# A change to a kernel

A Trainium2 kernel in raw Bass. Each change is traced through the code before it is run; then its result is given, and at the end why.

## The inputs

From the reference program:

~~~python
kernel_name = 'mk_perceiver_d1_seqx_r4_75c85e'
~~~

The reference program's inputs, by name, type and shape:

~~~text
x: float32 [2, 64, 256]
ctx_1024: float32 [2, 1024, 256]
L0_xattn_Wq: float32 [256, 256]
L0_xattn_Wk: float32 [256, 256]
L0_xattn_Wv: float32 [256, 256]
L0_xattn_gru_wih: float32 [768, 256]
L0_xattn_gru_whh: float32 [768, 256]
L0_xattn_gru_bih: float32 [768]
L0_xattn_gru_bhh: float32 [768]
L0_xattn_slot_norm_w: float32 [256]
L0_xattn_input_norm_w: float32 [256]
L0_ffn_Wg: float32 [256, 8]
L0_ffn_bg: float32 [8]
L0_ffn_W1: float32 [8, 256, 1024]
L0_ffn_b1: float32 [8, 1024]
L0_ffn_W2: float32 [8, 1024, 256]
L0_ffn_b2: float32 [8, 256]
L0_ffn_gamma: float32 [256]
L0_ffn_beta: float32 [256]
~~~

## The kernel

This version passes the check below. Parts that the changes do not touch are left out, as marked.

~~~python
from contextlib import ExitStack
import concourse.bass as bass
from concourse import mybir
F32 = mybir.dt.float32
I32 = mybir.dt.int32
U32 = mybir.dt.uint32
ALU = mybir.AluOpType
ACT = mybir.ActivationFunctionType
AX_X = mybir.AxisListType.X
P = 128
RSQRT_SEED = 1597463007.0
PI = 3.1415927410125732
class Steps:
    def __init__(self, sem):
        self.sem, self.base, self.local, self.turn, self.per_turn = sem, 0, 0, None, 0
# ... lines 16 to 24 left out
        self.base, self.local, self.turn, self.per_turn = self.base + self.local, 0, turn, per_turn
    def leave(self, turns):
        assert self.local == self.per_turn, (self.local, self.per_turn)
        self.base, self.local, self.turn = self.base + turns * self.per_turn, 0, None
def perceiver_layer(nc, x, ctx, attn_w, gru_w, expert_w, cols, rows, b2, out):
    B, M, D = ctx.shape
    T = x.shape[0]
    K = T // B
    C = D // P
    E = expert_w.shape[0]
    MT = M // P
    FC = (expert_w.shape[2] // (2 * C)) // P
    FF = FC * P
    G = 3 * C
    TURNS = 3
    HEADS = 16
    DK = D // HEADS
    RMS_EPS, SUM_EPS, LN_EPS, GATE_EPS = 1e-6, 1e-6, 1e-5, 1e-8
    SCALE = float(D) ** -0.5
    assert T == P and B == 2 and C == 2
    W_SLOT, W_IN = 0, C
    B_IH = 2 * C
    B_HH = B_IH + G
    B1 = B_HH + G
    WG = B1 + E * FC
    NCOLS = WG + C * E
    R_IN, R_BG, R_GAMMA, R_BETA = 0, D, D + E, 2 * D + E
    NROWS = 3 * D + E
    assert cols.shape[1] == NCOLS and rows.shape[1] == NROWS
    with ExitStack() as stack:
        def sb(name, shape, dt=F32):
# ... lines 56 to 62 stand in the diff
                n = 1
                for k in shape[1:]:
                    n *= k
                assert at[0] + n <= area.shape[1]
                view = area[:, at[0]:at[0] + n]
                at[0] += n
                if len(shape) == 3:
                    view = view.rearrange("p (a b) -> p a b", a=shape[1])
# ... lines 71 to 77 stand in the diff
        w_qk = sb("w_qk", [P, C, D])
        w_vi = sb("w_vi", [P, C, G * P])
        colv = sb("colv", [P, NCOLS])
        rowv = sb("rowv", [P, NROWS])
        b2s = sb("b2s", [E, D])
        xs = sb("xs", [P, D])
        xn = sb("xn", [P, D])
        ident = sb("ident", [P, P])
        ones = sb("ones", [P, P])
# ... lines 87 to 107 stand in the diff
        ms_v = sb("ms_v", [P, MT])
        ms_y = sb("ms_y", [P, MT])
        ms_a = sb("ms_a", [P, MT])
        r_ctx = sb("r_ctx", [P, B, MT])
        st6 = sb("st6", [P, 6])
        mv = sb("mv", [P, 2])
        s_v = sb("s_v", [P, 1])
# ... lines 115 to 121 stand in the diff
        ang = later([P, P])
        mixw = later([P, P])
        row_sum = sb("row_sum", [P, 1])
        row_inv = sb("row_inv", [P, 1])
        x2 = later([P, D])
        xf_t = later([P, C, T])
        gl = later([P, E])
        g8 = later([P, 8])
        gneg = later([P, 1])
        gsum = later([P, 1])
        ginv = later([P, 1])
        gtop = later([P, 8])
        gix = sb("gix", [P, 8], U32)
        gixf = later([P, 8])
        iota = sb("iota", [P, E])
        pick = later([P, 2, E])
        cw = later([P, E])
        cw_t = sb("cw_t", [E, P])
        h_t = later([P, 4, T])
        acc = later([P, D])
        fin = later([P, D])
        x_in, cols_in, rows_in, b2_in = sem("x_in"), sem("cols_in"), sem("rows_in"), sem("b2_in")
        aw_in, gw_in = sem("aw_in"), sem("gw_in")
        ctx_in = [sem(f"ctx_in{b}") for b in range(B)]
        expert_in = [sem(f"expert_in{e}") for e in range(E)]
        out_done = sem("out_done")
        pool_step, consts_ready = sem("pool_step"), sem("consts_ready")
        vec_step = sem("vec_step")
        ln_ready = sem("ln_ready")
        ctx_sq = sem("ctx_sq")
        r_ready = sem("r_ready")
        ctx_n_act, ctx_n_vec = sem("ctx_n_act"), sem("ctx_n_vec")
        pair_t = sem("pair_t")
        pair_act, pair_vec = sem("pair_act"), sem("pair_vec")
# ... lines 156 to 177 stand in the diff
            sem("ang_ready"), sem("sin_ready"), sem("sin2_ready"), sem("mix_exp"), sem("mix_ready"))
        mixed = sem("mixed")
        xf_ready = sem("xf_ready")
        gate_raw, gate_ready, gate_exp, cw_ready, cw_turned, cw_t_ready, bias2 = (
            sem("gate_raw"), sem("gate_ready"), sem("gate_exp"), sem("cw_ready"), sem("cw_turned"),
            sem("cw_t_ready"), sem("bias2"))
# ... lines 184 to 201 stand in the diff
        def pair_act_count(j):
            return j // 2 + 1
        def pair_vec_count(j):
            return (j + 1) // 2
        block = stack.enter_context(nc.Block())
        @block.sync
# ... lines 208 to 217 stand in the diff
                sp.dma_start(w1w2[:, e, :], expert_w[e]).then_inc(expert_in[e], 16)
            sp.wait_ge(fin_ready, 1)
            sp.dma_start(out[:, :], fin[:, :]).then_inc(out_done, 16)
            sp.wait_ge(out_done, 16)
        @block.gpsimd
        def _(pool):
            def diagonal(m, base):
                return pool.affine_select(out=m[:, :], in_=m[:, :], compare_op=ALU.not_equal, fill=1.0,
                                          base=base, pattern=[[-1, P]], channel_multiplier=1)
            pool.memset(ident[:, :], 0.0).then_inc(pool_step, 1)
# ... lines 228 to 245 stand in the diff
                act.wait_ge(ctx_in[b], 16)
                for t in range(1, MT, 2):
                    last = act.activation(squares_at(b, t), context_tile(b, t), ACT.Square,
                                          accum_out=ms[:, b, t:t + 1])
# ... lines 250 to 274 stand in the diff
            act.activation(mixw[:, :], mixw[:, :], ACT.Exp).then_inc(mix_exp, 1)
            act.wait_ge(gate_ready, 1)
            act.activation(gl[:, :], gl[:, :], ACT.Exp, bias=gneg[:, 0:1], accum_out=gsum[:, 0:1])\
               .then_inc(gate_exp, 1)
            for n in range(E * FC):
                act.wait_ge(hidden, n + 1)
                if n >= 4:
                    act.wait_ge(down_done, n - 3)
                act.activation(h_t[:, n % 4, :], bank[n % 4][:, 0:T], ACT.Gelu,
                               bias=colv[:, B1 + n:B1 + n + 1]).then_inc(gelu_done, 1)
        @block.tensor
        def _(pe):
# ... lines 287 to 293 stand in the diff
                for c in range(C):
                    last = pe.matmul(bank[7][:, i * D:(i + 1) * D], aw[:, 0, c, i * P:(i + 1) * P],
                                     aw[:, 1, c, :], start=(c == 0), stop=(c == C - 1))
            last.then_inc(w_qk_done, 1)
            def turn_pair(j):
                b, t = divmod(2 * j, MT)
                pe.wait_ge(ctx_n_vec, b * MT // 2 + t // 2 + 1)
                pe.wait_ge(ctx_n_act, b * MT // 2 + t // 2 + 1)
                if j >= 3:
                    if (j - 3) % 2:
                        pe.wait_ge(pair_vec, pair_vec_count(j - 3))
                    else:
                        pe.wait_ge(pair_act, pair_act_count(j - 3))
                for c in range(C):
                    for k in range(2):
                        o = (2 * c + k) * P
                        last = pe.transpose(bank[pair_banks[j % 3]][:, o:o + P],
                                            ctx_n[:, b, t + k, c * P:(c + 1) * P], ident[:, :])
                last.then_inc(pair_t, 1)
            for j in range(PAIRS // 2):
# ... lines 314 to 321 stand in the diff
            last.then_inc(w_vi_done, 1)
            for j in range(PAIRS // 2, PAIRS):
                turn_pair(j)
# ... lines 325 to 385 stand in the diff
            pe.wait_ge(consts_ready, CONSTS)
            pe.wait_ge(red_ready, 1)
            pe.matmul(bank[7][0:DK, 0:P], red[:, :], same_slot[:, :], start=True, stop=True).then_inc(m_raw, 1)
            pe.wait_ge(m_ready, 1)
            pe.matmul(bank[7][:, P:2 * P], m_t[:, :], m_t[:, :], start=True, stop=True).then_inc(ang_raw, 1)
            pe.wait_ge(mix_ready, 1)
            pe.matmul(bank[6][:, 0:D], mixw[:, :], xn[:, :], start=True, stop=True).then_inc(mixed, 1)
            pe.wait_ge(ln_ready, 3)
            for c in range(C):
                last = pe.transpose(bank[7][:, c * T:(c + 1) * T], xn[:, c * P:(c + 1) * P], ident[:, :])
            last.then_inc(x_t, 1)
            pe.wait_ge(xf_ready, 1)
            for c in range(C):
                last = pe.matmul(bank[6][:, 0:E], xf_t[:, c, :], colv[:, WG + c * E:WG + (c + 1) * E],
                                 start=(c == 0), stop=(c == C - 1))
            last.then_inc(gate_raw, 1)
            def up(n):
                e, f = divmod(n, FC)
                if f == 0:
                    pe.wait_ge(expert_in[e], 16)
                if n >= 4:
                    pe.wait_ge(gelu_done, n - 3)
                for c in range(C):
                    last = pe.matmul(bank[n % 4][:, 0:T], w1w2[:, e, c * FF + f * P:c * FF + (f + 1) * P],
                                     xf_t[:, c, :], start=(c == 0), stop=(c == C - 1))
                last.then_inc(hidden, 1)
            def down(n):
                e, f = divmod(n, FC)
# ... lines 414 to 416 left out
                o = C * FF + f * D
                last = pe.matmul(bank[4 + e % 2][:, 0:D], h_t[:, n % 4, :], w1w2[:, e, o:o + D],
                                 start=(f == 0), stop=(f == FC - 1))
                last.then_inc(down_done, 1)
            LAG = 2
            for n in range(E * FC + LAG):
# ... lines 423 to 426 left out
                if n == 6:
                    pe.wait_ge(cw_ready, 1)
                    pe.transpose(bank[7][0:E, 256:256 + P], cw[:, :], ident[:, :]).then_inc(cw_turned, 1)
                if n == 8:
                    pe.wait_ge(cw_t_ready, 1)
                    pe.wait_ge(b2_in, 16)
                    pe.matmul(bank[6][:, 256:256 + D], cw_t[:, :], b2s[:, :], start=True, stop=True)\
                      .then_inc(bias2, 1)
        @block.vector
        def _(dve):
            steps = Steps(vec_step)
            def step(instruction):
                dve.wait_ge(vec_step, steps.count(steps.after(instruction)))
            def rsqrt(mean, scale, eps, v, y, a, result):
                step(dve.tensor_scalar(v, mean, scale, eps, ALU.mult, ALU.add))
                step(dve.tensor_scalar(y.bitcast(I32), v.bitcast(I32), -0.5, RSQRT_SEED, ALU.mult, ALU.add))
                for last in (False, False, True):
                    step(dve.tensor_tensor(a, y, y, ALU.mult))
                    step(dve.scalar_tensor_tensor(out=a, in0=a, scalar=-0.5, in1=v, op0=ALU.mult, op1=ALU.mult))
                    step(dve.scalar_tensor_tensor(out=result if last else y, in0=a, scalar=1.5, in1=y,
                                                  op0=ALU.add, op1=ALU.mult))
            def layernorm_stats(src):
                step(dve.bn_stats(st6[:, :], src))
                step(dve.bn_aggr(mv[:, :], st6[:, :]))
                rsqrt(mv[:, 1:2], 1.0, LN_EPS, s_v[:, :], s_y[:, :], s_a[:, :], rstd[:, :])
            def layernorm(dst, src):
                layernorm_stats(src)
                return dve.tensor_scalar(dst, src, mv[:, 0:1], rstd[:, 0:1], ALU.subtract, ALU.mult)
# ... lines 455 to 466 stand in the diff
                    last = dve.tensor_tensor_reduce(squares_at(b, t), context_tile(b, t), context_tile(b, t), 1.0, 0.0,
                                                    ALU.mult, ALU.add, ms[:, b, t:t + 1])
                step(last)
                dve.wait_ge(ctx_sq, b + 1)
                rsqrt(ms[:, b, :], 1.0 / D, RMS_EPS, ms_v[:, :], ms_y[:, :], ms_a[:, :], ms_a[:, :])
# ... lines 472 to 478 stand in the diff
                    dve.wait_ge(rows_in, 16)
                    for i in range(C):
                        last = dve.scalar_tensor_tensor(
                            out=w_qk[:, i, :], in0=bank[7][:, i * D:(i + 1) * D],
                            scalar=colv[:, W_SLOT + i:W_SLOT + i + 1], in1=rowv[:, R_IN:R_IN + D],
                            op0=ALU.mult, op1=ALU.mult)
# ... lines 485 to 563 stand in the diff
            step(layernorm(xn[:, :], x1[:, :]))
            dve.tensor_reduce(red[:, :], xn[:, :].rearrange("p (h k) -> p k h", h=HEADS), AX_X, ALU.add)\
               .then_inc(red_ready, 1)
            dve.wait_ge(m_raw, 1)
            dve.tensor_scalar(m_t[:, :], bank[7][0:DK, 0:P], 1.0 / (B * HEADS), None, ALU.mult).then_inc(m_ready, 1)
            dve.wait_ge(ang_raw, 1)
            dve.tensor_scalar(ang[:, :], bank[7][:, P:2 * P], PI, -PI, ALU.min, ALU.max).then_inc(ang_ready, 1)
            dve.wait_ge(sin_ready, 1)
            dve.tensor_tensor(mixw[:, :], ang[:, :], ang[:, :], ALU.mult).then_inc(sin2_ready, 1)
            dve.wait_ge(consts_ready, CONSTS)
            dve.wait_ge(mix_exp, 1)
            dve.tensor_tensor_reduce(mixw[:, :], mixw[:, :], same_batch[:, :], 1.0, 0.0, ALU.mult, ALU.add,
                                     row_sum[:, :]).then_inc(mix_ready, 1)
            dve.wait_ge(mix_ready, 1)
            step(dve.reciprocal(row_inv[:, :], row_sum[:, :]))
            dve.wait_ge(mixed, 1)
            step(dve.scalar_tensor_tensor(out=x2[:, :], in0=bank[6][:, 0:D], scalar=row_inv[:, 0:1],
                                          in1=x1[:, :], op0=ALU.mult, op1=ALU.add))
            layernorm(xn[:, :], x2[:, :]).then_inc(ln_ready, 2)
            dve.wait_ge(x_t, 2)
            dve.tensor_copy(xf_t[:, :, :], bank[7][:, 0:C * T].rearrange("p (c k) -> p c k", c=C))\
               .then_inc(xf_ready, 1)
            dve.wait_ge(gate_raw, 1)
            step(dve.tensor_tensor(gl[:, :], bank[6][:, 0:E], rowv[:, R_BG:R_BG + E], ALU.add))
            dve.tensor_reduce(gneg[:, :], gl[:, :], AX_X, ALU.max, negate=True).then_inc(gate_ready, 1)
            dve.wait_ge(gate_exp, 1)
            step(dve.reciprocal(ginv[:, :], gsum[:, :]))
            step(dve.tensor_scalar(gl[:, :], gl[:, :], ginv[:, 0:1], None, ALU.mult))
            step(dve.max(g8[:, :], gl[:, :]))
            step(dve.max_index(gix[:, :], g8[:, :], gl[:, :]))
            step(dve.tensor_copy(gixf[:, :], gix[:, :]))
            step(dve.tensor_scalar(gtop[:, 0:1], g8[:, 0:1], g8[:, 1:2], GATE_EPS, ALU.add, ALU.add))
            step(dve.reciprocal(gtop[:, 1:2], gtop[:, 0:1]))
            step(dve.tensor_scalar(gtop[:, 2:4], g8[:, 0:2], gtop[:, 1:2], None, ALU.mult))
            for i in range(2):
                step(dve.tensor_scalar(pick[:, i, :], iota[:, :], gixf[:, i:i + 1], gtop[:, 2 + i:3 + i],
                                       ALU.is_equal, ALU.mult))
            dve.tensor_tensor(cw[:, :], pick[:, 0, :], pick[:, 1, :], ALU.add).then_inc(cw_ready, 1)
            dve.wait_ge(cw_turned, 1)
            dve.tensor_copy(cw_t[:, :], bank[7][0:E, 256:256 + P]).then_inc(cw_t_ready, 1)
            dve.wait_ge(bias2, 1)
            step(dve.tensor_copy(acc[:, :], bank[6][:, 256:256 + D]))
            dve.wait_ge(cw_ready, 1)
            for e in range(E):
                dve.wait_ge(down_done, FC * (e + 1))
                dve.scalar_tensor_tensor(out=acc[:, :], in0=bank[4 + e % 2][:, 0:D], scalar=cw[:, e:e + 1],
                                         in1=acc[:, :], op0=ALU.mult, op1=ALU.add).then_inc(y_folded, 1)
                dve.wait_ge(y_folded, e + 1)
            step(layernorm(acc[:, :], acc[:, :]))
# ... lines 613 to 619 stand in the diff
    from concourse.bass_utils import run_bass_kernel_spmd
    a = {k: np.asarray(v) for k, v in inputs.items()}
    B, K, D = a["x"].shape
    C = D // P
    E = a["L0_ffn_Wg"].shape[1]
    FF = a["L0_ffn_W1"].shape[2]
    def chunked(w):
        return w.reshape(-1, P, w.shape[-1]).transpose(1, 0, 2)
    def column(v):
        return v.reshape(-1, P).T
    x = a["x"].reshape(B * K, D)
    attn_w = np.stack([chunked(a[f"L0_xattn_W{n}"]) for n in "qkv"], axis=1)
    gru_w = np.stack([chunked(a[f"L0_xattn_gru_w{n}h"].T) for n in "ih"], axis=1)
    w1 = a["L0_ffn_W1"].reshape(E, C, P, FF).transpose(0, 2, 1, 3).reshape(E, P, C * FF)
    w2 = a["L0_ffn_W2"].reshape(E, FF // P, P, D).transpose(0, 2, 1, 3).reshape(E, P, C * FF)
    expert_w = np.concatenate([w1, w2], axis=2)
    cols = np.concatenate(
        [column(a["L0_xattn_slot_norm_w"]), column(a["L0_xattn_input_norm_w"]), column(a["L0_xattn_gru_bih"]),
         column(a["L0_xattn_gru_bhh"]), column(a["L0_ffn_b1"].reshape(-1)),
         chunked(a["L0_ffn_Wg"]).reshape(P, C * E)], axis=1)
    rows = np.concatenate([a["L0_xattn_input_norm_w"], a["L0_ffn_bg"], a["L0_ffn_gamma"], a["L0_ffn_beta"]])[None]
    arrays = {"in_x": x, "in_ctx": a["ctx_1024"], "in_attn_w": attn_w, "in_gru_w": gru_w,
              "in_expert_w": expert_w, "in_cols": cols, "in_rows": rows, "in_b2": a["L0_ffn_b2"]}
    arrays = {k: np.ascontiguousarray(v) for k, v in arrays.items()}
    nc = bacc.Bacc("TRN2", target_bir_lowering=False, num_devices=1)
    args = [nc.dram_tensor(n, v.shape, mybir.dt.from_np(v.dtype), kind="ExternalInput").ap()
            for n, v in arrays.items()]
# ... lines 647 to 649 left out
    return r.results[0]["out"].reshape(B, K, D)
~~~

## The check

Each version is built for the chip and then run in the instruction-level simulator with its race detector on. The run must end, and the outputs must be finite and agree with the reference within bounds. A version can fail by a data race, a semaphore race, a deadlock, NaN or inf, wrong values, a read of memory that it has not written, or a refusal by the build. The simulator fills memory that was never written with NaN and refuses most reads of bytes that still belong to an earlier tile. The race detector takes semaphore waits and drains, with what follows from them, as order. Queue order serves between TensorE's matmuls and transposes, except in the row-tile case below; on another engine it does not order a compute instruction's write after an earlier compute instruction's read, whatever the distance. It also counts as data races, when nothing orders them, two engines on one PSUM bank and 32-partition quadrant, reads included; two matmuls from different row tiles of one tiling mode into one bank and quadrant; and two Pool instructions in which different Q7 cores both read or both write the same 16 partitions, the cores being counted from each operand's start partition. A wait on an engine's compute instruction covers its earlier compute instructions. Most reads of SBUF or PSUM bytes last written under another tensor's name are refused, padding included.

## Change 1, to the kernel above

~~~diff
--- before.py
+++ after.py
@@ -56,7 +56,15 @@
             return stack.enter_context(nc.sbuf_tensor(name, shape, dt))
         def sem(name):
             return stack.enter_context(nc.semaphore(name))
-        bank = [stack.enter_context(nc.psum_tensor(f"bank{i}", [P, 512], F32)) for i in range(8)]
+        bank = [None] * 8
+        scores_ps = stack.enter_context(nc.psum_tensor("scores_ps", [P, B, MT, T], F32))
+        gates_ps = stack.enter_context(nc.psum_tensor("gates_ps", [P, 4 * C, T], F32))
+        for i in range(4):
+            bank[i] = scores_ps[:, i // 2, (i % 2) * MT // 2:(i % 2 + 1) * MT // 2, :].rearrange("p t k -> p (t k)")
+        for i in range(2):
+            bank[4 + i] = gates_ps[:, i * 2 * C:(i + 1) * 2 * C, :].rearrange("p g k -> p (g k)")
+        for i in (6, 7):
+            bank[i] = stack.enter_context(nc.psum_tensor(f"bank{i}", [P, 512], F32))[:, :]
         def inside(area):
             at = [0]
             def place(shape):
@@ -71,7 +79,7 @@
                 return view
             return place
         w1w2 = sb("w1w2", [P, E, 2 * C * FF])
-        ctx_n = sb("ctx_n", [P, B, MT, D])
+        ctx_n = sb("ctx_n", [P, B, MT, D + 1])
         ctx_t = sb("ctx_t", [P, C, B * M])
         aw = sb("aw", [P, 3, C, D])
         gw = sb("gw", [P, 2, C, G * P])
@@ -87,21 +95,24 @@
         same_batch = sb("same_batch", [P, P])
         same_slot = sb("same_slot", [P, P])
         slots = sb("slots", [P, C, T])
-        sq = [sb(f"sq{b}", [P, C, K]) for b in range(B)]
-        q_t = [sb(f"q_t{b}", [P, C, K]) for b in range(B)]
-        attn = [sb(f"attn{b}", [P, MT, K]) for b in range(B)]
-        mx = [sb(f"mx{b}", [P, MT]) for b in range(B)]
-        den = [sb(f"den{b}", [P, MT]) for b in range(B)]
-        u_t = [sb(f"u_t{b}", [P, C, K]) for b in range(B)]
-        rs_v = [sb(f"rs_v{b}", [P, K]) for b in range(B)]
-        rs_y = [sb(f"rs_y{b}", [P, K]) for b in range(B)]
-        rs_a = [sb(f"rs_a{b}", [P, K]) for b in range(B)]
-        gru_tile = inside(aw[:, :, :, :].rearrange("p w c d -> p (w c d)"))
-        rz = [gru_tile([P, 2 * C, K]) for b in range(B)]
-        hh = [gru_tile([P, C, K]) for b in range(B)]
-        hq = [gru_tile([P, C, K]) for b in range(B)]
-        nn = [gru_tile([P, C, K]) for b in range(B)]
-        n2 = [gru_tile([P, C, K]) for b in range(B)]
+        attn = sb("attn", [P, B, MT, K])
+        mx = sb("mx", [P, B, MT])
+        den = sb("den", [P, B, MT])
+        loop_tile = inside(aw[:, :, :, :].rearrange("p w c d -> p (w c d)"))
+        sq = loop_tile([P, C, T])
+        q_t = loop_tile([P, C, T])
+        rz = loop_tile([P, 2 * C, T])
+        hh = loop_tile([P, C, T])
+        hq = loop_tile([P, C, T])
+        nn = sb("nn", [P, C, T])
+        zh = sb("zh", [P, C, T])
+        u_n = sb("u_n", [P, D])
+        u_t = sb("u_t", [P, C, T])
+        rs_v = sb("rs_v", [P, T])
+        rs_y = sb("rs_y", [P, T])
+        rs_a = sb("rs_a", [P, T])
+        c_v = sb("c_v", [P, 1])
+        c_inv = sb("c_inv", [P, 1])
         b_rz = sb("b_rz", [P, 2 * C])
         b_hn = sb("b_hn", [P, C])
         ms = sb("ms", [P, B, MT])
@@ -115,7 +126,7 @@
         s_y = sb("s_y", [P, 1])
         s_a = sb("s_a", [P, 1])
         rstd = sb("rstd", [P, 1])
-        later = inside(ctx_n[:, :, :, :].rearrange("p b t d -> p (b t d)"))
+        later = inside(ctx_t[:, :, :].rearrange("p c m -> p (c m)"))
         x1 = later([P, D])
         red = later([P, DK])
         m_t = sb("m_t", [DK, P])
@@ -156,22 +167,24 @@
         x_t = sem("x_t")
         w_qk_done, w_vi_done = sem("w_qk_done"), sem("w_vi_done")
         w_out = sem("w_out")
-        slots_ready = [sem(f"slots_ready{b}") for b in range(B)]
-        sq_ready = [sem(f"sq_ready{b}") for b in range(B)]
-        q_raw = [sem(f"q_raw{b}") for b in range(B)]
-        gh_ready = [sem(f"gh_ready{b}") for b in range(B)]
-        q_ready = [sem(f"q_ready{b}") for b in range(B)]
-        scores_ready = [sem(f"scores_ready{b}") for b in range(B)]
-        shifted = [sem(f"shifted{b}") for b in range(B)]
-        exp_ready = [sem(f"exp_ready{b}") for b in range(B)]
-        attn_ready = [sem(f"attn_ready{b}") for b in range(B)]
-        u_raw = [sem(f"u_raw{b}") for b in range(B)]
-        u_ready = [sem(f"u_ready{b}") for b in range(B)]
-        gx_ready = [sem(f"gx_ready{b}") for b in range(B)]
-        rz_pre = [sem(f"rz_pre{b}") for b in range(B)]
-        rz_ready = [sem(f"rz_ready{b}") for b in range(B)]
-        n_pre = [sem(f"n_pre{b}") for b in range(B)]
-        n_ready = [sem(f"n_ready{b}") for b in range(B)]
+        slots_ready = sem("slots_ready")
+        sq_ready = sem("sq_ready")
+        q_raw = sem("q_raw")
+        gh_ready = sem("gh_ready")
+        q_ready = sem("q_ready")
+        scores_ready = sem("scores_ready")
+        shifted = sem("shifted")
+        exp_ready = sem("exp_ready")
+        attn_ready = sem("attn_ready")
+        u_raw = sem("u_raw")
+        u_n_ready = sem("u_n_ready")
+        u_turned = sem("u_turned")
+        u_ready = sem("u_ready")
+        gx_ready = sem("gx_ready")
+        r_gate = sem("r_gate")
+        z_gate = sem("z_gate")
+        n_pre = sem("n_pre")
+        n_ready = sem("n_ready")
         slots_back = sem("slots_back")
         red_ready, m_raw, m_ready, ang_raw = sem("red_ready"), sem("m_raw"), sem("m_ready"), sem("ang_raw")
         ang_ready, sin_ready, sin2_ready, mix_exp, mix_ready = (
@@ -184,18 +197,19 @@
         hidden, gelu_done, down_done, y_ready, y_folded = (
             sem("hidden"), sem("gelu_done"), sem("down_done"), sem("y_ready"), sem("y_folded"))
         fin_ready = sem("fin_ready")
-        scores = [bank[b][:, :].rearrange("p (t k) -> p t k", t=MT) for b in range(B)]
-        gates = [bank[2 + b][:, :].rearrange("p (g k) -> p g k", k=K) for b in range(B)]
-        misc = [bank[4 + b] for b in range(B)]
-        q_ps = [misc[b][:, 0:C * K].rearrange("p (c k) -> p c k", c=C) for b in range(B)]
-        ssq_ps = [misc[b][:, C * K:(C + 1) * K] for b in range(B)]
-        u_ps = [misc[b][:, (C + 1) * K:(2 * C + 1) * K].rearrange("p (c k) -> p c k", c=C) for b in range(B)]
-        sum_ps = [misc[b][:, (2 * C + 1) * K:(2 * C + 2) * K] for b in range(B)]
-        pair_banks = [0, 1, 6]
+        q_ps = bank[6][:, 0:C * T].rearrange("p (c k) -> p c k", c=C)
+        ssq_ps = bank[6][:, C * T:(C + 1) * T]
+        u_ps = bank[7][:, 0:D + 1]
+        GROUPS = 4
+        GT = B * MT // GROUPS
+        def group(tile, g):
+            b, half = divmod(g, GROUPS // B)
+            return tile[:, b, half * GT:(half + 1) * GT]
+        pair_banks = [0, 1, 2]
         PAIRS = B * MT // 2
         HN, XN = 2 * C, 3 * C
         def context_tile(b, t):
-            return ctx_n[:, b, t, :].rearrange("p (c m) -> p c m", c=C)
+            return ctx_n[:, b, t, 0:D].rearrange("p (c m) -> p c m", c=C)
         def squares_at(b, t):
             o = (b * MT + t) * P
             return ctx_t[:, :, o:o + P]
@@ -208,10 +222,10 @@
         def _(sp):
             sp.dma_start(xs[:, :], x[:, :]).then_inc(x_in, 16)
             sp.dma_start(colv[:, :], cols[:, :]).then_inc(cols_in, 16)
-            sp.dma_start(ctx_n[:, 0, :, :], ctx[0].rearrange("(p t) d -> p t d", t=MT)).then_inc(ctx_in[0], 16)
+            sp.dma_start(ctx_n[:, 0, :, 0:D], ctx[0].rearrange("(p t) d -> p t d", t=MT)).then_inc(ctx_in[0], 16)
             sp.dma_start(aw[:, :, :, :], attn_w[:, :, :, :]).then_inc(aw_in, 16)
             sp.dma_start(rowv[:, :], rows.to_broadcast([P, NROWS])).then_inc(rows_in, 16)
-            sp.dma_start(ctx_n[:, 1, :, :], ctx[1].rearrange("(p t) d -> p t d", t=MT)).then_inc(ctx_in[1], 16)
+            sp.dma_start(ctx_n[:, 1, :, 0:D], ctx[1].rearrange("(p t) d -> p t d", t=MT)).then_inc(ctx_in[1], 16)
             sp.dma_start(gw[:, :, :, :], gru_w[:, :, :, :]).then_inc(gw_in, 16)
             sp.dma_start(b2s[:, :], b2[:, :]).then_inc(b2_in, 16)
             for e in range(E):
@@ -228,18 +242,19 @@
             pool.wait_ge(pool_step, 1)
             diagonal(ident, 0).then_inc(consts_ready, 1)
             pool.memset(ones[:, :], 1.0).then_inc(consts_ready, 1)
+            pool.memset(ctx_n[:, :, :, D:D + 1], 1.0).then_inc(consts_ready, 1)
             pool.memset(same_batch[:, :], 0.0).then_inc(pool_step, 1)
             pool.memset(same_slot[:, :], 0.0).then_inc(pool_step, 1)
             pool.wait_ge(pool_step, 3)
             for b in range(B):
                 pool.memset(same_batch[b * K:(b + 1) * K, b * K:(b + 1) * K], 1.0).then_inc(consts_ready, 1)
-            pool.wait_ge(consts_ready, 2 + B)
+            pool.wait_ge(consts_ready, 3 + B)
             for i, base in enumerate((0, K, -K)):
                 diagonal(same_slot, base).then_inc(pool_step, 1)
                 pool.wait_ge(pool_step, 4 + i)
             pool.iota(iota[:, :], pattern=[[1, E]], base=0, channel_multiplier=0,
                       allow_small_or_imprecise_dtypes=True).then_inc(consts_ready, 1)
-        CONSTS = 2 + B + 1
+        CONSTS = 3 + B + 1
         @block.scalar
         def _(act):
             for b in range(B):
@@ -250,25 +265,28 @@
                 last.then_inc(ctx_sq, 1)
                 act.wait_ge(r_ready, b + 1)
                 for t in range(1, MT, 2):
-                    act.activation(ctx_n[:, b, t, :], ctx_n[:, b, t, :], ACT.Copy,
+                    act.activation(ctx_n[:, b, t, 0:D], ctx_n[:, b, t, 0:D], ACT.Copy,
                                    scale=r_ctx[:, b, t:t + 1]).then_inc(ctx_n_act, 1)
                 for j in range(b * MT // 2, (b + 1) * MT // 2, 2):
                     act.wait_ge(pair_t, j + 1)
-                    src = bank[pair_banks[j % 3]][:, :].rearrange("p (c m) -> p c m", c=C)
+                    src = bank[pair_banks[j % 3]].rearrange("p (c m) -> p c m", c=C)
                     act.activation(ctx_t[:, :, j * 2 * P:(j + 1) * 2 * P], src, ACT.Copy).then_inc(pair_act, 1)
             with act.Fori(0, TURNS) as turn:
-                for b in range(B):
-                    act.wait_ge(slots_ready[b], turn + 1)
-                    act.activation(sq[b][:, :, :], slots[:, :, b * K:(b + 1) * K], ACT.Square)\
-                       .then_inc(sq_ready[b], 1)
-                for b in range(B):
-                    act.wait_ge(shifted[b], turn + 1)
-                    act.activation(attn[b][:, :, :], attn[b][:, :, :], ACT.Exp).then_inc(exp_ready[b], 1)
-                for b in range(B):
-                    act.wait_ge(rz_pre[b], turn + 1)
-                    act.activation(rz[b][:, :, :], rz[b][:, :, :], ACT.Tanh, scale=0.5).then_inc(rz_ready[b], 1)
-                    act.wait_ge(n_pre[b], turn + 1)
-                    act.activation(nn[b][:, :, :], nn[b][:, :, :], ACT.Tanh).then_inc(n_ready[b], 1)
+                act.wait_ge(slots_ready, turn + 1)
+                act.activation(sq[:, :, :], slots[:, :, :], ACT.Square).then_inc(sq_ready, 1)
+                for g in range(GROUPS):
+                    act.wait_ge(shifted, turn * GROUPS + (g + 1))
+                    act.activation(group(attn, g), group(attn, g), ACT.Exp).then_inc(exp_ready, 1)
+                act.wait_ge(gx_ready, turn * 3 + 1)
+                for g in range(C):
+                    last = act.activation(rz[:, g, :], gates_ps[:, g, :], ACT.Tanh, scale=0.5, bias=b_rz[:, g:g + 1])
+                last.then_inc(r_gate, 1)
+                act.wait_ge(gx_ready, turn * 3 + 3)
+                for g in range(C, 2 * C):
+                    last = act.activation(rz[:, g, :], gates_ps[:, g, :], ACT.Tanh, scale=0.5, bias=b_rz[:, g:g + 1])
+                last.then_inc(z_gate, 1)
+                act.wait_ge(n_pre, turn + 1)
+                act.activation(nn[:, :, :], nn[:, :, :], ACT.Tanh).then_inc(n_ready, 1)
             act.wait_ge(ang_ready, 1)
             act.activation(ang[:, :], ang[:, :], ACT.Sin, scale=0.5).then_inc(sin_ready, 1)
             act.wait_ge(sin2_ready, 1)
@@ -287,7 +305,7 @@
             pe.wait_ge(consts_ready, 2)
             pe.wait_ge(ln_ready, 1)
             for c in range(C):
-                last = pe.transpose(bank[4][:, c * T:(c + 1) * T], xn[:, c * P:(c + 1) * P], ident[:, :])
+                last = pe.transpose(bank[6][:, c * T:(c + 1) * T], xn[:, c * P:(c + 1) * P], ident[:, :])
             last.then_inc(x_t, 1)
             pe.wait_ge(aw_in, 16)
             for i in range(C):
@@ -314,8 +332,8 @@
                 turn_pair(j)
             pe.wait_ge(gw_in, 16)
             for i in range(C):
-                for dst, g0, g1 in ((bank[2 + i][:, :], 0, 2 * C * P),
-                                    (bank[5][:, i * C * P:(i + 1) * C * P], 2 * C * P, G * P)):
+                for dst, g0, g1 in ((bank[4 + i], 0, 2 * C * P),
+                                    (bank[3][:, i * C * P:(i + 1) * C * P], 2 * C * P, G * P)):
                     for c in range(C):
                         last = pe.matmul(dst, aw[:, 2, c, i * P:(i + 1) * P], gw[:, 0, c, g0:g1],
                                          start=(c == 0), stop=(c == C - 1))
@@ -325,61 +343,51 @@
             pe.wait_ge(w_out, 2)
             pe.wait_ge(pair_act, PAIRS // 2)
             pe.wait_ge(pair_vec, PAIRS // 2)
-            def query(b, turn):
-                pe.wait_ge(slots_ready[b], turn + 1)
+            with pe.Fori(0, TURNS) as turn:
+                pe.wait_ge(slots_ready, turn + 1)
                 for i in range(C):
                     for c in range(C):
-                        pe.matmul(q_ps[b][:, i, :], w_qk[:, c, i * P:(i + 1) * P],
-                                  slots[:, c, b * K:(b + 1) * K], start=(c == 0), stop=(c == C - 1))
-                pe.wait_ge(sq_ready[b], turn + 1)
+                        pe.matmul(q_ps[:, i, :], w_qk[:, c, i * P:(i + 1) * P], slots[:, c, :],
+                                  start=(c == 0), stop=(c == C - 1))
+                pe.wait_ge(sq_ready, turn + 1)
                 for c in range(C):
-                    last = pe.matmul(ssq_ps[b], ones[:, :], sq[b][:, c, :], start=(c == 0), stop=(c == C - 1))
-                last.then_inc(q_raw[b], 1)
-            def hidden_gates(b):
+                    last = pe.matmul(ssq_ps, ones[:, :], sq[:, c, :], start=(c == 0), stop=(c == C - 1))
+                last.then_inc(q_raw, 1)
                 for g in range(G):
                     for c in range(C):
-                        last = pe.matmul(gates[b][:, g, :], gw[:, 1, c, g * P:(g + 1) * P],
-                                         slots[:, c, b * K:(b + 1) * K],
-                                         start=(g == 0 and c == 0), stop=False, skip_group_check=True)
-                last.then_inc(gh_ready[b], 1)
-            def score(b, turn):
-                pe.wait_ge(q_ready[b], turn + 1)
-                for t in range(MT):
-                    for c in range(C):
-                        o = (b * MT + t) * P
-                        last = pe.matmul(scores[b][:, t, :], ctx_t[:, c, o:o + P], q_t[b][:, c, :],
-                                         start=(c == 0), stop=(c == C - 1))
-                last.then_inc(scores_ready[b], 1)
-            def update(b, turn):
-                pe.wait_ge(attn_ready[b], turn + 1)
-                for t in range(MT):
-                    pe.matmul(sum_ps[b], ones[:, :], attn[b][:, t, :], start=(t == 0), stop=(t == MT - 1))
-                for i in range(C):
-                    for t in range(MT):
-                        last = pe.matmul(u_ps[b][:, i, :], ctx_n[:, b, t, i * P:(i + 1) * P],
-                                         attn[b][:, t, :], start=(t == 0), stop=(t == MT - 1))
-                last.then_inc(u_raw[b], 1)
-            def input_gates(b, turn):
-                pe.wait_ge(u_ready[b], turn + 1)
-                for g in range(G):
-                    dst = g if g < 2 * C else XN + g - 2 * C
-                    for c in range(C):
-                        last = pe.matmul(gates[b][:, dst, :], w_vi[:, c, g * P:(g + 1) * P], u_t[b][:, c, :],
-                                         start=False, stop=(g == G - 1 and c == C - 1), skip_group_check=True)
-                last.then_inc(gx_ready[b], 1)
-            with pe.Fori(0, TURNS) as turn:
-                query(0, turn)
-                hidden_gates(0)
-                score(0, turn)
-                query(1, turn)
-                hidden_gates(1)
-                score(1, turn)
-                update(0, turn)
-                input_gates(0, turn)
-                update(1, turn)
-                input_gates(1, turn)
-            for b in range(B):
-                pe.wait_ge(slots_ready[b], TURNS + 1)
+                        last = pe.matmul(gates_ps[:, g, :], gw[:, 1, c, g * P:(g + 1) * P], slots[:, c, :],
+                                         start=(g in (0, 2 * C) and c == 0), stop=False, skip_group_check=True)
+                last.then_inc(gh_ready, 1)
+                pe.wait_ge(q_ready, turn + 1)
+                for g in range(GROUPS):
+                    for k in range(GT):
+                        b, t = divmod(g * GT + k, MT)
+                        for c in range(C):
+                            o = (b * MT + t) * P
+                            last = pe.matmul(scores_ps[:, b, t, :], ctx_t[:, c, o:o + P], q_t[:, c, :],
+                                             start=(c == 0), stop=(c == C - 1))
+                    last.then_inc(scores_ready, 1)
+                for g in range(GROUPS):
+                    pe.wait_ge(attn_ready, turn * GROUPS + (g + 1))
+                    for k in range(GT):
+                        b, t = divmod(g * GT + k, MT)
+                        last = pe.matmul(u_ps[b * K:(b + 1) * K, :], attn[:, b, t, :], ctx_n[:, b, t, :],
+                                         start=(t == 0), stop=(t == MT - 1))
+                last.then_inc(u_raw, 1)
+                pe.wait_ge(u_n_ready, turn + 1)
+                for c in range(C):
+                    last = pe.transpose(q_ps[:, c, :], u_n[:, c * P:(c + 1) * P], ident[:, :])
+                last.then_inc(u_turned, 1)
+                pe.wait_ge(u_ready, turn + 1)
+                for gate in (0, 2, 1):
+                    for i in range(C):
+                        g = gate * C + i
+                        dst = XN + i if gate == 2 else g
+                        for c in range(C):
+                            last = pe.matmul(gates_ps[:, dst, :], w_vi[:, c, g * P:(g + 1) * P], u_t[:, c, :],
+                                             start=False, stop=(c == C - 1), skip_group_check=True)
+                    last.then_inc(gx_ready, 1)
+            pe.wait_ge(slots_ready, TURNS + 1)
             for c in range(C):
                 last = pe.transpose(bank[6][:, c * P:(c + 1) * P], slots[:, c, :], ident[:, :])
             last.then_inc(slots_back, 1)
@@ -455,12 +463,11 @@
             dve.wait_ge(x_in, 16)
             layernorm(xn[:, :], xs[:, :]).then_inc(ln_ready, 1)
             dve.wait_ge(cols_in, 16)
-            dve.tensor_tensor(b_rz[:, :], colv[:, B_IH:B_IH + 2 * C], colv[:, B_HH:B_HH + 2 * C], ALU.add)
+            step(dve.tensor_tensor(b_rz[:, :], colv[:, B_IH:B_IH + 2 * C], colv[:, B_HH:B_HH + 2 * C], ALU.add))
+            dve.tensor_scalar(b_rz[:, :], b_rz[:, :], 0.5, None, ALU.mult)
             dve.tensor_scalar(b_hn[:, :], colv[:, B_HH + 2 * C:B_HH + G], 0.5, None, ALU.mult)
             dve.wait_ge(x_t, 1)
-            for b in range(B):
-                src = bank[4][:, 0:C * T].rearrange("p (c k) -> p c k", c=C)[:, :, b * K:(b + 1) * K]
-                dve.tensor_copy(slots[:, :, b * K:(b + 1) * K], src).then_inc(slots_ready[b], 1)
+            dve.tensor_copy(slots[:, :, :], q_ps).then_inc(slots_ready, 1)
             for b in range(B):
                 dve.wait_ge(ctx_in[b], 16)
                 for t in range(0, MT, 2):
@@ -472,7 +479,7 @@
                 dve.tensor_copy(r_ctx[:, b, :], ms_a[:, :]).then_inc(r_ready, 1)
                 dve.wait_ge(r_ready, b + 1)
                 for t in range(0, MT, 2):
-                    dve.tensor_scalar(ctx_n[:, b, t, :], ctx_n[:, b, t, :], r_ctx[:, b, t:t + 1], None,
+                    dve.tensor_scalar(ctx_n[:, b, t, 0:D], ctx_n[:, b, t, 0:D], r_ctx[:, b, t:t + 1], None,
                                       ALU.mult).then_inc(ctx_n_vec, 1)
                 if b == 0:
                     dve.wait_ge(w_qk_done, 1)
@@ -485,79 +492,66 @@
                     last.then_inc(w_out, 1)
                 for j in range(b * MT // 2 + 1, (b + 1) * MT // 2, 2):
                     dve.wait_ge(pair_t, j + 1)
-                    src = bank[pair_banks[j % 3]][:, :].rearrange("p (c m) -> p c m", c=C)
+                    src = bank[pair_banks[j % 3]].rearrange("p (c m) -> p c m", c=C)
                     dve.tensor_copy(ctx_t[:, :, j * 2 * P:(j + 1) * 2 * P], src).then_inc(pair_vec, 1)
                 if b == 0:
                     dve.wait_ge(w_vi_done, 1)
                     for i in range(C):
                         w_in = colv[:, W_IN + i:W_IN + i + 1]
-                        dve.tensor_scalar(w_vi[:, i, 0:2 * C * P], bank[2 + i][:, :], w_in, None, ALU.mult)
-                        last = dve.tensor_scalar(w_vi[:, i, 2 * C * P:G * P], bank[5][:, i * C * P:(i + 1) * C * P],
+                        dve.tensor_scalar(w_vi[:, i, 0:2 * C * P], bank[4 + i], w_in, None, ALU.mult)
+                        last = dve.tensor_scalar(w_vi[:, i, 2 * C * P:G * P], bank[3][:, i * C * P:(i + 1) * C * P],
                                                  w_in, None, ALU.mult)
                     last.then_inc(w_out, 1)
-            def per_chunk(col, n):
-                return col.unsqueeze(2).to_broadcast([P, n, K])
-            def per_token(tile):
-                return tile.unsqueeze(1).to_broadcast([P, C, K])
-            def scale_query(b, turn):
-                dve.wait_ge(q_raw[b], turn + 1)
-                rsqrt(ssq_ps[b], 1.0 / D, RMS_EPS, rs_v[b][:, :], rs_y[b][:, :], rs_a[b][:, :], rs_a[b][:, :])
-                dve.scalar_tensor_tensor(out=q_t[b][:, :, :], in0=q_ps[b], scalar=SCALE,
-                                         in1=per_token(rs_a[b][:, :]), op0=ALU.mult, op1=ALU.mult)\
-                   .then_inc(q_ready[b], 1)
-            def shift_scores(b, turn):
-                dve.wait_ge(scores_ready[b], turn + 1)
-                step(dve.tensor_reduce(mx[b][:, :], scores[b], AX_X, ALU.max))
-                dve.tensor_tensor(attn[b][:, :, :], scores[b], mx[b][:, :].unsqueeze(2).to_broadcast([P, MT, K]),
-                                  ALU.subtract).then_inc(shifted[b], 1)
-            def normalise(b, turn):
-                dve.wait_ge(exp_ready[b], turn + 1)
-                step(dve.tensor_reduce(den[b][:, :], attn[b][:, :, :], AX_X, ALU.add))
-                step(dve.reciprocal(den[b][:, :], den[b][:, :]))
-                dve.tensor_tensor(attn[b][:, :, :], attn[b][:, :, :],
-                                  den[b][:, :].unsqueeze(2).to_broadcast([P, MT, K]), ALU.mult)\
-                   .then_inc(attn_ready[b], 1)
-            def hidden_n(b, turn):
-                dve.wait_ge(gh_ready[b], turn + 1)
-                step(dve.scalar_tensor_tensor(out=hh[b][:, :, :], in0=gates[b][:, HN:HN + C, :], scalar=0.5,
-                                              in1=per_chunk(b_hn[:, :], C), op0=ALU.mult, op1=ALU.add))
-                step(dve.tensor_tensor(hq[b][:, :, :], hh[b][:, :, :],
-                                       per_chunk(colv[:, B_IH + 2 * C:B_IH + G], C), ALU.add))
-            def scale_update(b, turn):
-                dve.wait_ge(u_raw[b], turn + 1)
-                step(dve.tensor_scalar(rs_v[b][:, :], sum_ps[b], SUM_EPS, None, ALU.add))
-                step(dve.reciprocal(rs_y[b][:, :], rs_v[b][:, :]))
-                dve.tensor_tensor(u_t[b][:, :, :], u_ps[b], per_token(rs_y[b][:, :]), ALU.mult)\
-                   .then_inc(u_ready[b], 1)
-            def gate(b, turn):
-                dve.wait_ge(gx_ready[b], turn + 1)
-                dve.tensor_tensor(rz[b][:, :, :], gates[b][:, 0:2 * C, :], per_chunk(b_rz[:, :], 2 * C), ALU.add)\
-                   .then_inc(rz_pre[b], 1)
-                step(dve.tensor_tensor(nn[b][:, :, :], gates[b][:, XN:XN + C, :], hq[b][:, :, :], ALU.add))
-                dve.wait_ge(rz_ready[b], turn + 1)
-                step(dve.tensor_tensor(n2[b][:, :, :], rz[b][:, 0:C, :], hh[b][:, :, :], ALU.mult))
-                dve.tensor_tensor(nn[b][:, :, :], nn[b][:, :, :], n2[b][:, :, :], ALU.add).then_inc(n_pre[b], 1)
-                mine = slots[:, :, b * K:(b + 1) * K]
-                dve.wait_ge(n_ready[b], turn + 1)
-                step(dve.tensor_tensor(n2[b][:, :, :], mine, nn[b][:, :, :], ALU.subtract))
-                step(dve.scalar_tensor_tensor(out=n2[b][:, :, :], in0=rz[b][:, C:2 * C, :], scalar=1.0,
-                                              in1=n2[b][:, :, :], op0=ALU.add, op1=ALU.mult))
-                dve.scalar_tensor_tensor(out=mine, in0=n2[b][:, :, :], scalar=0.5, in1=nn[b][:, :, :],
-                                         op0=ALU.mult, op1=ALU.add).then_inc(slots_ready[b], 1)
+            def per_chunk(col):
+                return col.unsqueeze(2).to_broadcast([P, C, T])
+            def per_slot(tile):
+                return tile.unsqueeze(2).to_broadcast([P, GT, K])
+            def shift_scores(g, turn):
+                b = g * GT // MT
+                mine = group(scores_ps, g)[:, :, b * K:(b + 1) * K]
+                dve.wait_ge(scores_ready, turn * GROUPS + (g + 1))
+                step(dve.tensor_reduce(group(mx, g), mine, AX_X, ALU.max))
+                dve.tensor_tensor(group(attn, g), mine, per_slot(group(mx, g)), ALU.subtract).then_inc(shifted, 1)
+            def normalise(g, turn):
+                dve.wait_ge(exp_ready, turn * GROUPS + (g + 1))
+                step(dve.tensor_reduce(group(den, g), group(attn, g), AX_X, ALU.add))
+                step(dve.reciprocal(group(den, g), group(den, g)))
+                dve.tensor_tensor(group(attn, g), group(attn, g), per_slot(group(den, g)), ALU.mult)\
+                   .then_inc(attn_ready, 1)
             with dve.Fori(0, TURNS) as turn:
                 steps.enter(turn, STEPS_PER_TURN)
-                scale_query(0, turn)
-                scale_query(1, turn)
-                shift_scores(0, turn)
-                hidden_n(0, turn)
-                normalise(0, turn)
-                shift_scores(1, turn)
-                hidden_n(1, turn)
-                normalise(1, turn)
-                scale_update(0, turn)
-                gate(0, turn)
-                scale_update(1, turn)
-                gate(1, turn)
+                dve.wait_ge(q_raw, turn + 1)
+                rsqrt(ssq_ps, 1.0 / D, RMS_EPS, rs_v[:, :], rs_y[:, :], rs_a[:, :], rs_a[:, :])
+                dve.scalar_tensor_tensor(out=q_t[:, :, :], in0=q_ps, scalar=SCALE,
+                                         in1=rs_a[:, :].unsqueeze(1).to_broadcast([P, C, T]),
+                                         op0=ALU.mult, op1=ALU.mult).then_inc(q_ready, 1)
+                dve.wait_ge(gh_ready, turn + 1)
+                step(dve.scalar_tensor_tensor(out=hh[:, :, :], in0=gates_ps[:, HN:HN + C, :], scalar=0.5,
+                                              in1=per_chunk(b_hn[:, :]), op0=ALU.mult, op1=ALU.add))
+                step(dve.tensor_tensor(hq[:, :, :], hh[:, :, :], per_chunk(colv[:, B_IH + 2 * C:B_IH + G]), ALU.add))
+                for g in range(GROUPS):
+                    shift_scores(g, turn)
+                    if g >= 1:
+                        normalise(g - 1, turn)
+                normalise(GROUPS - 1, turn)
+                dve.wait_ge(u_raw, turn + 1)
+                step(dve.tensor_scalar(c_v[:, :], u_ps[:, D:D + 1], SUM_EPS, None, ALU.add))
+                step(dve.reciprocal(c_inv[:, :], c_v[:, :]))
+                dve.tensor_scalar(u_n[:, :], u_ps[:, 0:D], c_inv[:, 0:1], None, ALU.mult).then_inc(u_n_ready, 1)
+                dve.wait_ge(u_turned, turn + 1)
+                dve.tensor_copy(u_t[:, :, :], q_ps).then_inc(u_ready, 1)
+                dve.wait_ge(r_gate, turn + 1)
+                step(dve.tensor_tensor(zh[:, :, :], rz[:, 0:C, :], hh[:, :, :], ALU.mult))
+                step(dve.tensor_tensor(hq[:, :, :], hq[:, :, :], zh[:, :, :], ALU.add))
+                dve.wait_ge(gx_ready, turn * 3 + 2)
+                dve.tensor_tensor(nn[:, :, :], gates_ps[:, XN:XN + C, :], hq[:, :, :], ALU.add).then_inc(n_pre, 1)
+                dve.wait_ge(z_gate, turn + 1)
+                step(dve.tensor_scalar(hh[:, :, :], rz[:, C:2 * C, :], 0.5, 0.5, ALU.mult, ALU.add))
+                step(dve.tensor_tensor(zh[:, :, :], hh[:, :, :], slots[:, :, :], ALU.mult))
+                step(dve.tensor_scalar(hh[:, :, :], hh[:, :, :], -1.0, 1.0, ALU.mult, ALU.add))
+                dve.wait_ge(n_ready, turn + 1)
+                step(dve.tensor_tensor(nn[:, :, :], nn[:, :, :], hh[:, :, :], ALU.mult))
+                dve.tensor_tensor(slots[:, :, :], nn[:, :, :], zh[:, :, :], ALU.add).then_inc(slots_ready, 1)
             steps.leave(TURNS)
             dve.wait_ge(slots_back, 1)
             step(dve.tensor_tensor(x1[:, :], bank[6][:, 0:D], xs[:, :], ALU.add))
@@ -613,7 +607,7 @@
             step(dve.tensor_tensor(acc[:, :], acc[:, :], rowv[:, R_GAMMA:R_GAMMA + D], ALU.mult))
             step(dve.tensor_tensor(x2[:, :], x2[:, :], rowv[:, R_BETA:R_BETA + D], ALU.add))
             dve.tensor_tensor(fin[:, :], acc[:, :], x2[:, :], ALU.add).then_inc(fin_ready, 1)
-STEPS_PER_TURN = 44
+STEPS_PER_TURN = 33
 def kernel(**inputs):
     import numpy as np
     import concourse.bacc as bacc
~~~

### Trace

1. Hunks in order.
   - PSUM: `scores_ps` (banks 0-3), `gates_ps` (4-5), and bank 6 and 7 as separate tensors; `bank[i]` becomes an AP.
   - `ctx_n` rows grow to D+1.
   - Per-batch loop tiles are merged. `sq`, `q_t`, `rz`, `hh`, `hq` sit inside `aw`; `nn`, `u_t`, `rs_*` are tensors of their own, and `zh`, `u_n`, `c_*` are new.
   - `later` moves from `ctx_n` to `ctx_t`.
   - Semaphores are merged; `u_n_ready`, `u_turned`, `r_gate`, `z_gate` are new.
   - `q_ps`, `ssq_ps`, `u_ps`, `group` and `pair_banks` = 0, 1, 2 are defined.
   - The context DMAs write 0:D.
   - Pool sets column D to 1.0; `CONSTS` becomes 6.
   - The ACT, PE and DVE loops are rewritten, and steps per turn become 33.

2. PSUM shapes. The shape of `ctx` gives M = 1024, hence MT = 8, with D = 256, T = 128 and K = 64. `scores_ps` holds 2·8·128 = 2048 floats, four banks. `gates_ps` holds 8·128 = 1024, two banks. Banks 6 and 7 make eight. `bank[1]` takes t from 4 to 8, which is 512 floats. This fits.

3. Does `loop_tile` fit in `aw`, and is it free when written? 256+256+512+256+256 = 1536, and `aw` has 3·2·256 = 1536. The first ACT write is `sq`, and `slots_ready` reaches 1 very early. However, ACT has already passed `wait_ge(pair_t, 15)` for j = 14. PE issues the w_qk and w_vi matmuls, the readers of `aw`, before pair 8, and MATMULs complete in program order. DVE writes `q_t` after `w_vi_done`. Both are ordered. The `later` tiles total roughly 2100 floats of 4096 in `ctx_t`, and `x1` is written only after `slots_back`.

4. Step count per turn: rsqrt 2 + 9 = 11; `hh` and `hq` 2; four shifts 4; four normalises 8; `c_v` and `c_inv` 2; `zh` and `hq` 2; `hh`, `zh`, `hh` 3; `nn` 1. The total is 33, equal to the constant.

5. Setup banks. The x transpose goes to bank 6 and DVE copies it before `slots_ready`. w_vi uses banks 4, 5 and 3, while pairs use 0, 1 and 2, so they are disjoint. The loop begins after `w_out` 2 and both pair counts of 8, so every setup reader has finished.

6. Accumulation bits in `gates_ps`. The starts at g = 0 and g = 4 clear banks 4 and 5. HN is chunks 4-5 and XN is chunks 6-7. The XN write with `start=False` finds clear bits and overwrites; its c = 1 adds. r and z add onto the hidden part. The numbers come out right, as the Trainium skill's PSUM page describes for `first_mm` followed by clear bits.

7. Who writes column D of `ctx_n`? The DMAs and both scalings touch only 0:D. The writer is `pool.memset(ctx_n[:, :, :, D:D + 1], 1.0).then_inc(consts_ready, 1)`, the third increment after ident and ones. The reader is PE: `pe.matmul(u_ps[b * K:(b + 1) * K, :], attn[:, b, t, :], ctx_n[:, b, t, :], ...)`, 257 columns wide. Which wait joins them? PE starts with `pe.wait_ge(consts_ready, 2)`, which ident and ones alone satisfy. The next PE wait on that semaphore is `CONSTS`, after the loop. Could another engine carry the order? DVE waits for `CONSTS` only after its loop. ACT never waits on it. SP never waits on Pool in its printed lines. `pool_step` is waited on only by Pool. So for turn 0, g = 0, the chain attn_ready ← exp_ready ← shifted ← scores_ready contains nothing from the third memset. In time the memset would be long finished, but the detector does not take timing as order. This access pair is unordered.

8. Gate banks during the input part. PE runs `for gate in (0, 2, 1)`. Gate 0 writes chunks 0-1 (bank 4) and raises `gx_ready` to 1. Gate 2 writes chunks 6-7 (bank 5), count 2. Gate 1 writes chunks 2-3 (bank 4), count 3. ACT, after `wait_ge(gx_ready, turn * 3 + 1)`, reads `gates_ps[:, 0, :]` and `[:, 1, :]` in bank 4 over all partitions. Is there a PE wait on `r_gate` before gate 1? None stands in the loop: after `wait_ge(u_ready, turn + 1)` all twelve matmuls issue without a wait. PE's writes to chunks 2-3 may therefore coincide with ACT's reads of chunks 0-1, in the same bank and quadrants. The Trainium skill's PSUM page says the hardware does not arbitrate there and raises `PSUM_COLLISION`, disjoint columns included. The four bank-5 matmuls in between give distance, not order.

9. The same question for bank 5: DVE reads XN after count 2, while PE is then on bank 4 and ACT reads only bank 4. DVE's HN read precedes `u_n_ready`, hence precedes the gate 2 writes. The next turn's start waits for `slots_ready`, which follows DVE's `z_gate` and `n_ready` waits. Nothing open here.

10. Scores: group g fills exactly bank g with 4·128 floats, so DVE reading group 0 does not meet PE writing group 1. `u_ps` writes partitions 0-63 and then 64-127, separate quadrants, 257 floats, in bank 7; DVE reads after `u_raw`. The transposes into `q_ps` follow `u_n_ready`, after all DVE reads of bank 6.

11. `b_rz` has its last write on DVE without a step. ACT reads it after `gx_ready`, which follows the later DVE increment of `u_ready`, and a wait covers earlier instructions. Tanh of 0.5·x + 0.5·b is correct. 0.5·tanh + 0.5 gives z, and slots = n(1−z) + z·h is right.

12. Semaphore counts: `shifted`, `exp_ready` and `attn_ready` rise by 4 per turn on single engines, and `gx_ready` by 3. Each wait has one producer, so no ambiguous increment appears, and no cycle appears either. SBUF grows by only about a kilobyte.

13. Forecast: values and progress should hold, but two accesses are unordered on every run by the semaphore graph. These are the Pool memset of column D against the u matmul, met in turn 0, and then PE on bank 4 against ACT's r-gate read. Both are data races, the first being met earlier.

Verdict before the run: it fails with a data race (chance of passing: 4 in 100).

### Result

The version failed with a data race.

~~~text
RaceCondition: Single-core race (core 0)
READ(ctx_n) without proper synchronization with prior op WRITE(ctx_n) which is Pool instruction #9, but this READ is only synchronized with Pool instructions through #8.
Prior Instruction I-79 :  PL Memset out=[dt.float32@ctx_n_set+256:[[4112, 128], [257, 16]]] mode=Const constant=1065353216  update:S[consts_ready]++1
Current Instruction I-507 :  PE Matmult wait:S[attn_ready]>=R[PE_tmp_504] out=[dt.float32@bank7_set:[[512, 64], [1, 257]]] in=[dt.float32@ctx_n_set:[[4112, 128], [1, 257]], dt.float32@attn_set:[[1024, 128], [1, 64]]] start_tensor_calc=True stop_tensor_calc=False tile_size=(128, 64) tile_position=(0, 0) 
~~~

## Trying a fix

Step 7: I-79, Pool instruction #9, is its column-D memset; I-507 is its u matmul, covered only through #8 by count 2. PE must wait for 3, in its opening wait. Step 8's bank-4 overlap remains, so gate 1 must also wait for `r_gate`.

~~~diff
--- before.py
+++ after.py
@@ -303,5 +303,5 @@
         @block.tensor
         def _(pe):
-            pe.wait_ge(consts_ready, 2)
+            pe.wait_ge(consts_ready, 3)
             pe.wait_ge(ln_ready, 1)
             for c in range(C):
@@ -381,4 +381,6 @@
                 pe.wait_ge(u_ready, turn + 1)
                 for gate in (0, 2, 1):
+                    if gate == 1:
+                        pe.wait_ge(r_gate, turn + 1)
                     for i in range(C):
                         g = gate * C + i
~~~

Count 3 covers ident, ones and the column-D memset, and Pool reaches it without PE. `r_gate` rises once per turn and needs only the first `gx_ready` increment, already raised before gate 1, so no cycle forms; ACT's bank-4 reads now precede those writes. No memory or DVE step is added. The remaining risk is a further fault in the rewritten loop or the left-out lines that the first message hid. Chance of passing: 88 in 100.

The patched version passed the check.

The pass confirms that count 3 orders the memset before PE's reads, and the loop still ends with agreeing values; the patched version was not run on a chip. The patch cures the fault. It gives up PE's opening transposes before the memset and the overlap of gate 1 with ACT's r reads. A wait for 3 just before PE's `Fori` would also do. No run tested either hunk alone, so the `r_gate` hunk rests on the code.

## Why change 1 failed

A read on PE of bytes that Pool wrote needs a path of waits from the write, by the check and the message. Before the change `ctx_n` had no Pool-written column: the sums used `ones`, which count 2 covers. In each batch's gate bank, the hidden n part was read before the input matmuls, which waited for `u_ready`; the r, z and input n parts were read only after all of them.

On a chip the missing edge is real, as the Trainium skill's architecture page says of unsynced engines. The memset is likely long finished by then, so a wrong denominator is possible but not shown (not run). The unguarded gate bank is the sharper risk: the PSUM page reports `PSUM_COLLISION` and wrong data for overlapping accesses.

The trace in hindsight. The forecast before the first run was right, and step 7 decided it. Two steps give false counts, though their conclusions stand. With MT = 8, `PAIRS` is 8, so j ends at 7. In step 3 the last wait of ACT is `wait_ge(pair_t, 7)` for j = 6, not 15 for j = 14, and PE issues the w_vi matmuls before pair 4, not pair 8. In step 5 the loop begins after pair counts of 4 each (`PAIRS // 2`), not 8. Recounting gives 1536 floats in `aw`, 33 steps, twelve input-gate matmuls with four in bank 5, and 1096 bytes of SBUF growth. Step 8's bank-4 conflict was not reached by the message, but the code shows it unordered; the patched version no longer has it, because of the `r_gate` wait. The pass of the patched version supports the conclusions of steps 3, 5, 9 and 10 for the checker.

To carry over. When a change adds another constant behind a counting semaphore, recount the threshold of every engine that reads the new bytes before its next wait on that semaphore. When two engines access one PSUM bank in the same quadrants, even in disjoint columns, look for a path of waits that orders the two accesses, whichever comes first.
